# A change to a kernel

A Trainium2 kernel in raw Bass. Each change is traced through the code before it is run; then its result is given, and at the end why.

## The inputs

From the reference program:

~~~python
kernel_name = 'mk_decoder_preln_d1_seqx_r4_0e5453'
~~~

The reference program's inputs, by name, type and shape:

~~~text
x: float32 [8, 512, 256]
ctx_1024: float32 [8, 512, 256]
L0_attn_W_A: float32 [16, 256]
L0_attn_W_V: float32 [256, 256]
L0_attn_W_O: float32 [256, 256]
L0_attn_b_O: float32 [256]
L0_xattn_WK: float32 [256, 256]
L0_xattn_WV: float32 [256, 256]
L0_xattn_WQ: float32 [256, 256]
L0_ffn_router_w: float32 [256, 16]
L0_ffn_wg_r: float32 [16, 256, 64]
L0_ffn_wu_r: float32 [16, 256, 64]
L0_ffn_wd_r: float32 [16, 64, 256]
L0_ffn_wg_s: float32 [2, 256, 128]
L0_ffn_wu_s: float32 [2, 256, 128]
L0_ffn_wd_s: float32 [2, 128, 256]
~~~

## The kernel

This version passes the check below. Parts that the changes do not touch are left out, as marked.

~~~python
from contextlib import ExitStack
import concourse.bass as bass
from concourse import mybir
P = 128
ALU = mybir.AluOpType
ACT = mybir.ActivationFunctionType
AX = mybir.AxisListType
F32 = mybir.dt.float32
F16 = mybir.dt.float16
BF16 = mybir.dt.bfloat16
U32 = mybir.dt.uint32
I32 = mybir.dt.int32
B, S, E = 8, 512, 256
H, D = 16, 16
NE, MR = 16, 64
C = S // P
K2 = E // P
NSH = 2
PAIRS = NE * MR // P
MID = NSH + PAIRS
PAD = P
ZROW = PAD + S
EPS = 1e-5
NEG = -1e30
SLOTS = 3
X_H = 256.0
X_W = 64.0
X_Z = 4096.0
X_V = 16.0
X_MIX = 64.0
X_QK = 1024.0
X_Q = 256.0
X_VX = 16.0
X_P = 4096.0
X_MID = 16.0
TURNED = ["mix.0", "mix.1", "combT", "h2.0", "h2.1", "pt0", "pt1", "pt2", "pt3", "h3.0", "h3.1", "h1.0", "h1.1", "none"]
SCORE = ["z", "g0", "g1", "g2", "s0", "s1", "g3", "s2", "g4", "s3", "g5", "g6", "g7", "g8", "g9", "none"]
ROWS = (["logit", "v0", "v2", "u0", "o0", "o2", "u1", "u2", "u3", "u4", "p0", "u5", "p1", "u6", "p2", "u7"]
        + ["p3", "u8", "u9", "none"])
AHEAD = 3
CONTEXT_AT = {4: (3, (0, 1)), 5: (3, (2, 3)), 6: (4, (0, 1)), 7: (4, (2, 3)), 8: (5, (0, 1, 2, 3))}
SAME_PAIR = {5: 2, 6: 4, 7: 6}
CONTEXT_IN = {2: 6, 3: 7}
UNITS = 4
class Signal:
    def __init__(self, sem, per_round, before=0):
        self.sem, self.per_round, self.before = sem, per_round, before
    def at(self, n, count):
        return n * self.per_round + (count + self.before)
class Banks:
    def __init__(self, order, banks, ready, taken):
        assert len(order) % 2 == 0
        self.order, self.banks = order, banks
        self.reached = {}
        n = len(order)
        self.ready, self.taken = Signal(ready, n, n), Signal(taken, n, n)
    def bank(self, use):
        return self.banks[self.order.index(use) % 2]
    def is_ready(self, it, use):
        return self.ready.at(it, self.order.index(use) + 1)
    def was_ready(self, it, use):
        return self.ready.at(it, self.order.index(use) + 1 - len(self.order))
    def is_taken(self, it, use):
        return self.taken.at(it, self.order.index(use) + 1)
    def is_free(self, it, use):
        return self.taken.at(it, self.order.index(use) - 1)
    def reach(self, eng, signal, it, use=None):
        key = (id(eng), signal is self.ready)
        at = self.reached.get(key, 0)
        to = len(self.order) if use is None else self.order.index(use)
        if to > at:
            eng.wait_ge(signal.sem, signal.at(it, at))
            eng.sem_inc(signal.sem, to - at)
        self.reached[key] = 0 if use is None else to + 1
    def fill(self, pe, it, use):
        self.reach(pe, self.ready, it, use)
        pe.wait_ge(self.taken.sem, self.is_free(it, use))
    def take(self, dve, it, use):
        self.reach(dve, self.taken, it, use)
    def begin(self, eng, signal, use):
        eng.sem_inc(signal.sem, self.order.index(use))
        self.reached[(id(eng), signal is self.ready)] = self.order.index(use)
def three_passes(pe, out, stationary, moving, start, stop, **kw):
    pe.matmul(out, stationary[0], moving[0], start=start, stop=False, **kw)
    pe.matmul(out, stationary[0], moving[1], start=False, stop=False, **kw)
    return pe.matmul(out, stationary[1], moving[0], start=False, stop=stop, **kw)
def decoder_layer(nc, x, ctxT, wa, wv, wo, bo, wq, wk, wvx, rw, gu_s, wd_s, gu_r, wd_r, out):
    with ExitStack() as ctx:
        def sb(name, shape, dt=F32):
            return ctx.enter_context(nc.sbuf_tensor(name, shape, dt))
        def bank(name, shape=(P, 512), dt=F32):
            return ctx.enter_context(nc.psum_tensor(name, list(shape), dt))
        def sem(name):
            return ctx.enter_context(nc.semaphore(name))
        def sig(name, per_batch, before=0):
            return Signal(sem(name), per_batch, before)
# ... lines 97 to 106 left out
        NS, NR = 2 * NSH * P, 2 * PAIRS * P
# ... lines 108 to 184 left out
        EARLY, MIDDLE = names.index("wk") + 1, names.index("rw")
# ... lines 186 to 191 left out
        staged, at = {}, 0
        for name, _, _, k, n in loads:
            if name in borrowed:
                buffer, c = borrowed[name]
                flat = buffer[:, c:c + k * n // E].rearrange("p c e -> p (c e)")
            else:
                flat = stage[:, at:at + k * n]
                at += k * n
# ... lines 200 to 212 left out
        score = Banks(SCORE, [bank(f"score{k}") for k in range(2)], sem("score_ready"), sem("score_taken"))
        rows = Banks(ROWS, [bank(f"rows{k}") for k in range(2)], sem("rows_ready"), sem("rows_taken"))
        wide = bank("wide", [P, 2, 512])
        comb_dram = nc.dram_tensor("comb_scratch", [NE, S], F32, kind="Internal").ap()
        q_dram = nc.dram_tensor("q_scratch", [B, P, 2 * K2 * S], F16, kind="Internal").ap()
        v_dram = nc.dram_tensor("v_scratch", [B, P, 2 * C * E], F16, kind="Internal").ap()
        z_dram = nc.dram_tensor("z_scratch", [B, 2 * H, ZROW], F16, kind="Internal").ap()
# ... lines 220 to 277 left out
        y_ready = sig("y_ready", 1)
        y_taken = sig("y_taken", 1, 2)
        def hold(eng, signal, value):
            eng.wait_ge(signal.sem, value)
            eng.sem_inc(held[eng.engine], 1)
        def backwards(row):
            return row.rearrange("p (c t) -> p c t", t=P)[:, :, ::-1]
        def parts(t, *index):
            return [t[(slice(None), a, *index)] for a in range(2)]
        def iterations(eng, iteration, start=1):
            if start <= 0:
                iteration(0, True, False, False, True)
            if start <= 1:
                iteration(1, True, True, False, True)
            for it, c in CONTEXT_IN.items():
                iteration(it, True, True, True, True, c)
            with eng.Fori(2 + len(CONTEXT_IN), B - 1) as it:
                iteration(it, True, True, True, True)
            iteration(B - 1, True, True, True, False)
            iteration(B, False, True, True, False)
            iteration(B + 1, False, False, True, False)
        def context_unit(n, u, half):
            if u < K2:
                return pairs[n][0][:, half, u], X_Q / X_QK
            return (pairs[n][1][:, half, 2 * (u - K2):2 * (u - K2) + 2].rearrange("p c e -> p (c e)"), X_VX / X_W)
        block = ctx.enter_context(nc.Block())
        @block.sync
        def _(sp):
            def load_x(b):
                sp.wait_ge(h_ready[0].sem, h_ready[0].at(b, 0))
                sp.wait_ge(x_biased.sem, x_biased.at(b, 0))
                sp.dma_start(x_in[:], x[b].rearrange("(c p) e -> p c e", p=P)).then_inc(x_loaded.sem, 16)
            def load_context(n):
                if n >= 2:
                    sp.wait_ge(c_split.sem, c_split.at(n - 2 if n < B - 1 else n - 1, K2))
                sp.dma_start(cT_ins[n], ctxT[n].rearrange("(k p) s -> p k s", p=P)).then_inc(c_loaded[n], 16)
            def store_context(n):
                sp.wait_ge(ctx_taken.sem, ctx_taken.at(n, UNITS))
                for dram, buf, inner in ((q_dram, pairs[n][0], "p a k s -> p (a k s)"),
                                         (v_dram, pairs[n][1], "p a c e -> p (a c e)")):
                    sp.dma_start(dram[n], buf.rearrange(inner)).then_inc(ctx_stored[n], 16)
            def fetch_context(it, b):
                if isinstance(b, int):
                    sp.wait_ge(ctx_stored[b], 32)
                sp.wait_ge(rows.ready.sem, rows.is_ready(it, "p3"))
                sp.dma_start(qT[:].rearrange("p a k s -> p (a k s)"), q_dram[b]).then_inc(ctx_loaded.sem, 16)
                sp.dma_start(vx[:].rearrange("p a c e -> p (a c e)"), v_dram[b]).then_inc(ctx_loaded.sem, 16)
# ... lines 325 to 336 left out
            def iteration(it, f, m, d, n, c=None):
# ... lines 338 to 382 left out
                if d:
                    sp.wait_ge(y_taken.sem, y_taken.at(it - 2, 1))
                    sp.dma_start(out[it - 2].rearrange("(c p) e -> p c e", p=P), x_out[:]).then_inc(y_stored.sem, 16)
            iteration(0, True, False, False, True)
# ... lines 387 to 391 left out
        def _(pool):
# ... lines 393 to 408 left out
            def reciprocal_deviation(b, n):
                hold(pool, aggr_done[n], aggr_done[n].at(b, 1))
                pool.tensor_scalar(var_eps[n][:], mean_var[n][:, :, 1], EPS, X_H ** -2, ALU.add,
                                   ALU.mult).then_inc(eps_added[n].sem, 1)
                pool.wait_ge(eps_added[n].sem, eps_added[n].at(b, 1))
                pool.tensor_tensor(rstd[n][:], var_eps[n][:], minus_half[:], ALU.pow).then_inc(rstd_done[n].sem, 1)
            def part_mid(b, j):
                pool.wait_ge(mid_hi.sem, mid_hi.at(b, j + 1))
                pool.tensor_tensor(mid[:, 1, j % SLOTS], gated[:, j % SLOTS], mid[:, 0, j % SLOTS],
                                   ALU.subtract).then_inc(mid_split.sem, 1)
            def add_bias(b):
                pool.wait_ge(bo_loaded, 16)
                for c in range(C):
                    last = pool.tensor_tensor(x_bo[:, c], x_in[:, c], b_o[:], ALU.add)
                last.then_inc(x_biased.sem, 1)
            def part_context_columns(n):
                for k in range(K2):
                    pool.wait_ge(c_hi.sem, c_hi.at(n, k + 1))
                    pool.tensor_tensor(cTs[n % 2][:, 1, k], cT_ins[n][:, k], cTs[n % 2][:, 0, k],
                                       ALU.subtract).then_inc(c_split.sem, 1)
            def iteration(it, f, m, d, n, c=None):
# ... lines 430 to 460 left out
                for j in range(MID):
# ... lines 462 to 465 left out
                    if first and j in (0, 2):
                        part_context_columns(4 + j // 2)
                    if n and j == (4 if d else 5 if m else 1):
                        reciprocal_deviation(it + 1, 0)
                    if m and j == (8 if first else 6):
                        reciprocal_deviation(it - 1, 2)
            reciprocal_deviation(0, 0)
            iterations(pool, iteration, 0)
        @block.scalar
        def _(act):
            act.sem_inc(mix_taken.sem, 2)
            act.sem_inc(y_stored.sem, 16)
            def part_weights(some):
                for i in some:
                    n, k, at = pieces[i]
                    name, _, dst, _, _ = loads[n]
                    act.wait_ge(w_loaded[n], 16)
                    act.activation(dst[:, 0, k, at], staged[name][:, k, at], ACT.Copy, scale=X_W).then_inc(w_hi, 1)
            def part_product():
                for k in range(K2):
                    act.wait_ge(qk_product, k + 1)
                    act.activation(w_qk[:, 0, k], wide[:, k, 0:E], ACT.Copy,
                                   scale=X_QK / (X_W * X_W * 16)).then_inc(qk_hi, 1)
            def part_turned(it, b, dst, hi, use, scale=1.0, reverse=False):
                for k in range(K2):
                    act.wait_ge(turned.ready.sem, turned.is_ready(it, f"{use}.{k}"))
                    src = turned.bank(f"{use}.{k}")[:]
                    act.activation(dst[:, 0, k], backwards(src) if reverse else src, ACT.Copy,
                                   scale=scale).then_inc(hi.sem, 1)
            def take_mix(b, g):
                act.wait_ge(mix_ready.sem, mix_ready.at(b, g + 1))
                act.activation(mix[:, :, P * g:P * g + P].rearrange("p c (h d) -> p h c d", d=D),
                               wide[:, g].rearrange("p (h c d) -> p h c d", c=C, d=D),
                               ACT.Copy, scale=X_MIX / (X_Z * X_V)).then_inc(mix_taken.sem, 1)
            def part_values(it, b, c):
                act.wait_ge(rows.ready.sem, rows.is_ready(it, f"v{c}"))
                act.activation(val[:, 0, c:c + 2].rearrange("p c e -> p (c e)"), rows.bank(f"v{c}")[:], ACT.Copy,
                               scale=X_V / (X_H * X_W)).then_inc(val_hi.sem, 1)
            def part_context_columns(n):
                act.wait_ge(c_loaded[n], 16)
                if n >= 2:
                    act.wait_ge(ctx_ready.sem, ctx_ready.at(n - 2, UNITS))
                for k in range(K2):
                    act.activation(cTs[n % 2][:, 0, k], cT_ins[n][:, k], ACT.Copy).then_inc(c_hi.sem, 1)
            def part_context(n, units):
                if n in SAME_PAIR and 0 in units:
                    act.wait_ge(ctx_stored[SAME_PAIR[n]], 32)
                for u in units:
                    act.wait_ge(ctx_ready.sem, ctx_ready.at(n, u + 1))
                    dst, scale = context_unit(n, u, 0)
                    act.activation(dst, wide[:, u % 2], ACT.Copy, scale=scale).then_inc(ctx_hi.sem, 1)
            def exp_scores(it, b, c):
                act.wait_ge(score_maxed.sem, score_maxed.at(b, c + 1))
                n = P * (c + 1)
                act.activation(prob[:, c % 2, 0:n], score.bank(f"s{c}")[:, 0:n], ACT.Exp, bias=s_bias[:, c:c + 1],
                               scale=1 / (X_Q * X_H), accum_out=s_sum[:, c:c + 1]).then_inc(prob_ready.sem, 1)
            def part_prob(it, b, c):
                act.wait_ge(turned.ready.sem, turned.is_ready(it, f"pt{c}"))
                n = P * (c + 1)
                act.activation(probT[:, 0, c % 2, 0:n], turned.bank(f"pt{c}")[:, 0:n], ACT.Copy,
                               scale=X_P).then_inc(probT_hi.sem, 1)
            def tanh(it, b, j):
                act.wait_ge(mid_split.sem, mid_split.at(b, j + 1 - SLOTS))
                act.wait_ge(score.ready.sem, score.is_ready(it, f"g{j}"))
                act.activation(gated[:, j % SLOTS], score.bank(f"g{j}")[:], ACT.Tanh,
                               scale=0.5 / (X_H * X_W)).then_inc(tanh_done.sem, 1)
            def part_mid(b, j):
                act.wait_ge(gated_done.sem, gated_done.at(b, j + 1))
                act.activation(mid[:, 0, j % SLOTS], gated[:, j % SLOTS], ACT.Copy).then_inc(mid_hi.sem, 1)
            def iteration(it, f, m, d, n, c=None):
# ... lines 536 to 569 left out
                if c is not None:
                    part_context_columns(c)
                for j in range(AHEAD):
                    if c is not None and j == 1:
                        part_context(c, range(UNITS))
# ... lines 575 to 581 left out
                if m:
                    part_turned(it, it - 1, h2T, h2T_hi, "h2")
                    exp_scores(it, it - 1, 0)
                    exp_scores(it, it - 1, 1)
                for j in range(AHEAD, MID):
                    if d:
                        part_mid(it - 2, j - 1)
                        tanh(it, it - 2, j)
                    if m and j < C + AHEAD:
                        part_prob(it, it - 1, j - AHEAD)
                        if j - 1 < C:
                            exp_scores(it, it - 1, j - 1)
                    if first and j == AHEAD:
                        part_context_columns(4)
                    if first and j in CONTEXT_AT:
# ... lines 597 to 601 left out
                    part_turned(it, it - 1, h3T, h3T_hi, "h3")
                if d:
                    part_mid(it - 2, MID - 1)
                if n:
                    part_turned(it, it + 1, h1T, h1T_hi, "h1", reverse=True)
            part_weights(range(EARLY))
            part_turned(-1, 0, h1T, h1T_hi, "h1", reverse=True)
            part_product()
            part_weights(range(EARLY, MIDDLE))
            part_context_columns(0)
            iteration(0, True, False, False, True)
            iterations(act, iteration)
        @block.vector
        def _(dve):
            turned.begin(dve, turned.taken, "h1.0")
            for banks in (score, rows):
                dve.sem_inc(banks.taken.sem, len(banks.order))
            for n in range(3):
                dve.sem_inc(h_ready[n].sem, 1)
            dve.sem_inc(y_taken.sem, 2)
            def part_weights(some):
                for i in some:
                    n, k, at = pieces[i]
                    name, _, dst, _, _ = loads[n]
                    dve.wait_ge(w_hi, i + 1)
                    dve.scalar_tensor_tensor(dst[:, 1, k, at], staged[name][:, k, at], X_W, dst[:, 0, k, at],
                                             ALU.mult, ALU.subtract).then_inc(w_lo, 1)
            def part_product():
                for k in range(K2):
                    dve.wait_ge(qk_hi, k + 1)
                    dve.scalar_tensor_tensor(w_qk[:, 1, k], wide[:, k, 0:E], X_QK / (X_W * X_W * 16), w_qk[:, 0, k],
                                             ALU.mult, ALU.subtract).then_inc(qk_lo, 1)
            def statistics(n, src, blocks):
                for c in blocks:
                    last = dve.bn_stats(stats[n][:, c], src[:, c])
                return last
            def aggregate(b, n, last):
                last.then_inc(stats_done[n].sem, 1)
                hold(dve, stats_done[n], stats_done[n].at(b, 1))
                for c in range(C):
                    last = dve.bn_aggr(mean_var[n][:, c], stats[n][:, c])
                last.then_inc(aggr_done[n].sem, 1)
            def normalise(b, it, n, src, dst, first=False):
                if not first:
                    dve.wait_ge(turned.ready.sem, turned.was_ready(it, f"h{n + 1}.1"))
                dve.wait_ge(rstd_done[n].sem, rstd_done[n].at(b, 1))
                for c in range(C):
                    last = dve.tensor_scalar(dst[:, c], src[:, c], mean_var[n][:, c, 0:1], rstd[n][:, c:c + 1],
                                             ALU.subtract, ALU.mult)
                last.then_inc(h_ready[n].sem, 1)
            def part_turned(it, b, dst, hi, use, reverse=False):
                for k in range(K2):
                    turned.take(dve, it, f"{use}.{k}")
                    dve.wait_ge(hi.sem, hi.at(b, k + 1))
                    src = turned.bank(f"{use}.{k}")[:]
                    dve.tensor_tensor(dst[:, 1, k], backwards(src) if reverse else src, dst[:, 0, k],
                                      ALU.subtract).then_inc(turned.taken.sem, 1)
            def part_values(it, b, c):
                rows.take(dve, it, f"v{c}")
                dve.wait_ge(val_hi.sem, val_hi.at(b, c // 2 + 1))
                dve.scalar_tensor_tensor(val[:, 1, c:c + 2].rearrange("p c e -> p (c e)"), rows.bank(f"v{c}")[:],
                                         X_V / (X_H * X_W), val[:, 0, c:c + 2].rearrange("p c e -> p (c e)"),
                                         ALU.mult, ALU.subtract).then_inc(rows.taken.sem, 1)
            def part_context(n, units):
                for u in units:
                    dve.wait_ge(ctx_hi.sem, ctx_hi.at(n, u + 1))
                    hi, scale = context_unit(n, u, 0)
                    lo, _ = context_unit(n, u, 1)
                    dve.scalar_tensor_tensor(lo, wide[:, u % 2], scale, hi, ALU.mult,
                                             ALU.subtract).then_inc(ctx_taken.sem, 1)
            def score_max(it, b, c):
                score.take(dve, it, f"s{c}")
                dve.wait_ge(score.ready.sem, score.is_ready(it, f"s{c}"))
                dve.reduce_max(s_nmax[:, c:c + 1], score.bank(f"s{c}")[:, 0:P * (c + 1)], AX.X,
                               negate=True).then_inc(row_max.sem, 1)
                dve.wait_ge(row_max.sem, row_max.at(b, c + 1))
                dve.tensor_scalar(s_bias[:, c:c + 1], s_nmax[:, c:c + 1], 1 / (X_Q * X_H), None,
                                  ALU.mult).then_inc(score_maxed.sem, 1)
            def score_sum(it, b, c):
                dve.wait_ge(prob_ready.sem, prob_ready.at(b, c + 1))
                dve.tensor_scalar(s_scaled[:, c:c + 1], s_sum[:, c:c + 1], X_P * X_VX, None,
                                  ALU.mult).then_inc(prob_scaled.sem, 1)
                dve.wait_ge(prob_scaled.sem, prob_scaled.at(b, c + 1))
                dve.reciprocal(s_rsum[:, c:c + 1], s_scaled[:, c:c + 1]).then_inc(score.taken.sem, 1)
            def part_prob(it, b, c):
                turned.take(dve, it, f"pt{c}")
                dve.wait_ge(probT_hi.sem, probT_hi.at(b, c + 1))
                n = P * (c + 1)
                dve.scalar_tensor_tensor(probT[:, 1, c % 2, 0:n], turned.bank(f"pt{c}")[:, 0:n], X_P,
                                         probT[:, 0, c % 2, 0:n], ALU.mult, ALU.subtract).then_inc(turned.taken.sem, 1)
            def attended(it, c):
                rows.take(dve, it, f"p{c}")
                dve.wait_ge(score.taken.sem, score.is_taken(it, f"s{c}"))
                dve.wait_ge(rows.ready.sem, rows.is_ready(it, f"p{c}"))
                dve.scalar_tensor_tensor(x_res[:, c], rows.bank(f"p{c}")[:, 0:E], s_rsum[:, c:c + 1], x_res[:, c],
                                         ALU.mult, ALU.add).then_inc(rows.taken.sem, 1)
            def gate(it, b, j):
                to = gated[:, j % SLOTS]
                score.take(dve, it, f"g{j}")
                rows.take(dve, it, f"u{j}")
                dve.wait_ge(tanh_done.sem, tanh_done.at(b, j + 1))
                dve.scalar_tensor_tensor(to, to, 1.0, score.bank(f"g{j}")[:], ALU.add,
                                         ALU.mult).then_inc(score.taken.sem, 1)
                dve.wait_ge(score.taken.sem, score.is_taken(it, f"g{j}"))
                if j >= NSH:
                    loaded = comb_loaded[2 * (j - NSH) // PAIRS]
                    dve.wait_ge(loaded.sem, loaded.at(b, 32))
                    dve.tensor_tensor(to, to, comb_rows[:, j - NSH], ALU.mult).then_inc(opened.sem, 1)
                    dve.wait_ge(opened.sem, opened.at(b, j - NSH + 1))
                dve.wait_ge(rows.ready.sem, rows.is_ready(it, f"u{j}"))
                dve.scalar_tensor_tensor(to, to, X_MID / (2 * (X_H * X_W) ** 2), rows.bank(f"u{j}")[:], ALU.mult,
                                         ALU.mult).then_inc(rows.taken.sem, 1)
                dve.wait_ge(rows.taken.sem, rows.is_taken(it, f"u{j}"))
                dve.sem_inc(gated_done.sem, 1)
            def route(it, b):
                rows.take(dve, it, "logit")
                dve.wait_ge(rows.ready.sem, rows.is_ready(it, "logit"))
                dve.tensor_scalar(logit[:], rows.bank("logit")[:, 0:C * NE].rearrange("p (c e) -> p c e", c=C),
                                  1 / (X_H * X_W), None, ALU.mult).then_inc(rows.taken.sem, 1)
                hold(dve, rows.taken, rows.is_taken(it, "logit"))
                for c in range(C):
                    last = dve.max(top[:, c], logit[:, c])
                last.then_inc(topped.sem, 1)
                hold(dve, topped, topped.at(b, 1))
                for c in range(C):
                    last = dve.max_index(top_i[:, c], top[:, c], logit[:, c])
                last.then_inc(top_found.sem, 1)
                dve.tensor_tensor(e2_in[:], top[:, :, 1], top[:, :, 0], ALU.subtract).then_inc(shifted.sem, 1)
                dve.tensor_tensor(l_shift[:], logit[:], top[:, :, 0:1].to_broadcast([P, C, NE]),
                                  ALU.subtract).then_inc(shifted.sem, 1)
                dve.wait_ge(top_found.sem, top_found.at(b, 1))
                dve.tensor_copy(top_f[:], top_i[:, :, 0:2]).then_inc(weighed.sem, 1)
            def weigh(b):
                dve.wait_ge(l_exped.sem, l_exped.at(b, 2))
                dve.reduce_sum(l_sum[:], l_exp[:], AX.X).then_inc(weighed.sem, 1)
                dve.tensor_scalar(w_one[:], e2[:], 1.0, None, ALU.add).then_inc(weighed.sem, 1)
                dve.wait_ge(weighed.sem, weighed.at(b, 3))
                dve.scalar_tensor_tensor(w_den[:], l_sum[:], 1e-9, w_one[:], ALU.mult, ALU.add).then_inc(weighed.sem, 1)
                dve.wait_ge(weighed.sem, weighed.at(b, 4))
                dve.reciprocal(w_1[:], w_den[:]).then_inc(weighed.sem, 1)
                dve.wait_ge(weighed.sem, weighed.at(b, 5))
                dve.tensor_tensor(w_2[:], w_1[:], e2[:], ALU.mult).then_inc(weighed.sem, 1)
                dve.wait_ge(weighed.sem, weighed.at(b, 6))
                for c in range(C):
                    dve.tensor_scalar(comb1[:, c], expert_no[:], top_f[:, c, 0:1], w_1[:, c:c + 1],
                                      ALU.is_equal, ALU.mult)
                    last = dve.tensor_scalar(comb2[:, c], expert_no[:], top_f[:, c, 1:2], w_2[:, c:c + 1],
                                             ALU.is_equal, ALU.mult)
                last.then_inc(weighed.sem, 1)
                dve.wait_ge(weighed.sem, weighed.at(b, 7))
                dve.tensor_tensor(comb[:], comb1[:], comb2[:], ALU.add).then_inc(weighed.sem, 1)
            def take_comb(it):
                turned.take(dve, it, "combT")
                dve.wait_ge(turned.ready.sem, turned.is_ready(it, "combT"))
                dve.tensor_copy(combT[:], turned.bank("combT")[0:NE, :]).then_inc(turned.taken.sem, 1)
            def x_statistics(b):
                dve.wait_ge(x_loaded.sem, x_loaded.at(b, 16))
                aggregate(b, 0, statistics(0, x_in, range(C)))
            def iteration(it, f, m, d, n, c=None):
                first = f and m and not d
                if first:
                    part_context(1, (0, 1))
                    part_weights(range(10, 12))
                    part_context(1, (2, 3))
                    part_weights(range(12, len(pieces)))
                if f:
                    score.take(dve, it, "z")
                    dve.wait_ge(score.ready.sem, score.is_ready(it, "z"))
                    dve.reduce_max(z_nmax[:], score.bank("z")[0:H, :], AX.X, negate=True).then_inc(z_maxed.sem, 1)
                    dve.wait_ge(z_maxed.sem, z_maxed.at(it, 1))
                    dve.tensor_scalar(z_bias[:], z_nmax[:], D ** -0.5 / (X_H * X_W), None,
                                      ALU.mult).then_inc(z_maxed.sem, 1)
                if d:
                    route(it, it - 2)
                    if not m:
                        score.take(dve, it, "g0")
                        rows.take(dve, it, "u0")
                if f:
                    dve.wait_ge(z_exped.sem, z_exped.at(it, 1))
                    dve.reciprocal(z_rsum[:], z_sum[:]).then_inc(score.taken.sem, 1)
                if d:
                    weigh(it - 2)
                if f:
                    part_values(it, it, 0)
                if m:
                    part_turned(it, it - 1, mixT, mixT_hi, "mix")
                if f:
                    part_values(it, it, 2)
                if f and not m:
                    part_context(0, (0, 1))
                    x_statistics(1)
                    part_context(0, (2, 3))
                    normalise(1, 0, 0, x_in, h1)
                    part_weights(range(MIDDLE, 10))
                if d and m:
                    take_comb(it)
                if d:
                    gate(it, it - 2, 0)
                if m:
                    dve.wait_ge(x_biased.sem, x_biased.at(it - 1, 1))
                    dve.wait_ge(x_kept.sem, x_kept.at(it - 2, 1))
                    for k in range(0, C, 2):
                        rows.take(dve, it, f"o{k}")
                        dve.wait_ge(rows.ready.sem, rows.is_ready(it, f"o{k}"))
                        dve.scalar_tensor_tensor(x_res[:, k:k + 2],
                                                 rows.bank(f"o{k}")[:].rearrange("p (c e) -> p c e", c=2),
                                                 1 / (X_MIX * X_W), x_bo[:, k:k + 2], ALU.mult,
                                                 ALU.add).then_inc(rows.taken.sem, 1)
                        hold(dve, rows.taken, rows.is_taken(it, f"o{k}"))
                        last = statistics(1, x_res, range(k, k + 2))
                    aggregate(it - 1, 1, last)
                if d and not m:
                    take_comb(it)
                if c is not None:
                    part_context(c, range(UNITS))
                if d:
                    gate(it, it - 2, 1)
                if first:
                    part_context(2, (0, 1))
                if m:
                    normalise(it - 1, it, 1, x_res, h2)
                if first:
                    part_context(2, (2, 3))
                if d:
                    gate(it, it - 2, 2)
                if m:
                    part_turned(it, it - 1, h2T, h2T_hi, "h2")
                    for k in range(2):
                        score_max(it, it - 1, k)
                    for k in range(2):
                        score_sum(it, it - 1, k)
                for j in range(AHEAD, MID):
                    if d:
                        gate(it, it - 2, j)
                    if m:
                        at = j - AHEAD
                        if not d and at < C:
                            part_prob(it, it - 1, at)
                        if 0 <= at - 1 < C:
                            attended(it, at - 1)
                        if 0 <= at - 2 < C - 1:
                            hold(dve, rows.taken, rows.is_taken(it, f"p{at - 2}"))
                            statistics(2, x_res, [at - 2])
                        if d and at < C:
                            part_prob(it, it - 1, at)
                        if j - 1 < C:
                            score_max(it, it - 1, j - 1)
                            score_sum(it, it - 1, j - 1)
                        if at == C:
                            hold(dve, rows.taken, rows.is_taken(it, "p3"))
                            aggregate(it - 1, 2, statistics(2, x_res, [C - 1]))
                        if at == C + 1:
                            normalise(it - 1, it, 2, x_res, h3)
                    if first and j in CONTEXT_AT:
                        part_context(*CONTEXT_AT[j])
                    if n and m:
                        if j == 5:
                            x_statistics(it + 1)
                        if j == C + AHEAD:
                            normalise(it + 1, it, 0, x_in, h1)
                if not d:
                    for banks in (score, rows):
                        banks.reach(dve, banks.taken, it)
                if m:
                    part_turned(it, it - 1, h3T, h3T_hi, "h3")
                if n:
                    part_turned(it, it + 1, h1T, h1T_hi, "h1", reverse=True)
                if d:
                    dve.wait_ge(x_kept.sem, x_kept.at(it - 2, 1))
                    dve.wait_ge(y_ready.sem, y_ready.at(it - 2, 1))
                    for g in range(2):
                        last = dve.scalar_tensor_tensor(
                            x_out[:, 2 * g:2 * g + 2], wide[:, g].rearrange("p (c e) -> p c e", c=2),
                            1 / (X_MID * X_W), x_out[:, 2 * g:2 * g + 2], ALU.mult, ALU.add)
                    last.then_inc(y_taken.sem, 1)
                for banks in (turned, score, rows) if d else (turned,):
                    banks.reach(dve, banks.taken, it)
            x_statistics(0)
            part_weights(range(2))
            normalise(0, -1, 0, x_in, h1, first=True)
            part_weights(range(2, EARLY))
            part_turned(-1, 0, h1T, h1T_hi, "h1", reverse=True)
            turned.reach(dve, turned.taken, -1)
            part_product()
            part_weights(range(EARLY, MIDDLE))
            iteration(0, True, False, False, True)
            iterations(dve, iteration)
        @block.tensor
        def _(pe):
            turned.begin(pe, turned.ready, "h1.0")
            for banks in (score, rows):
                pe.sem_inc(banks.ready.sem, len(banks.order))
            pe.wait_ge(const_made, 9)
            def turn(it, use, src):
                for k in range(K2):
                    turned.fill(pe, it, f"{use}.{k}")
                    for c in range(C):
                        last = pe.transpose(turned.bank(f"{use}.{k}")[:, P * c:P * c + P], src[:, c, P * k:P * k + P],
                                            ident[:])
                    last.then_inc(turned.ready.sem, 1)
            def project(it, use, src, w):
                rows.fill(pe, it, use)
                for c in range(2):
                    at = P * (int(use[-1]) + c)
                    for k in range(K2):
                        last = three_passes(pe, rows.bank(use)[:, E * c:E * c + E], parts(src, k, slice(at, at + P)),
                                            parts(w, k, slice(None)), start=(k == 0), stop=(k == K2 - 1))
                last.then_inc(rows.ready.sem, 1)
            def context(n, units):
                if 0 in units:
                    pe.wait_ge(c_split.sem, c_split.at(n, K2))
                for u in units:
                    if ctx_taken.at(n, u - 1) > 0:
                        pe.wait_ge(ctx_taken.sem, ctx_taken.at(n, u - 1))
                    for c in range(2):
                        for k in range(K2):
                            if u < K2:
                                if c:
                                    continue
                                last = three_passes(pe, wide[:, u], parts(w_qk, k, slice(P * u, P * u + P)),
                                                    parts(cTs[n % 2], k, slice(None)), start=(k == 0),
                                                    stop=(k == K2 - 1))
                            else:
                                at = P * (2 * (u - K2) + c)
                                last = three_passes(pe, wide[:, u % 2, E * c:E * c + E],
                                                    parts(cTs[n % 2], k, slice(at, at + P)),
                                                    parts(w_vx, k, slice(None)), start=(k == 0), stop=(k == K2 - 1))
                    last.then_inc(ctx_ready.sem, 1)
            def toeplitz(it, b, g):
                if g == 0:
                    pe.wait_ge(toep_loaded.sem, toep_loaded.at(b, 32))
                    pe.wait_ge(rows.taken.sem, rows.is_taken(it - 1, "v2"))
                    pe.wait_ge(y_taken.sem, y_taken.at(b, -1))
                for n in range(H // 2):
                    head = H // 2 * g + n
                    acc = wide[:, g, C * D * n:C * D * (n + 1)].rearrange("p (c d) -> p c d", c=C)
                    for delta in range(C):
                        last = three_passes(pe, acc[:, delta:C, :], parts(toep, head, slice(P * delta, P * delta + P)),
                                            parts(val, slice(0, C - delta), slice(D * head, D * head + D)),
                                            start=(delta == 0), stop=(delta == C - 1), skip_group_check=True)
                last.then_inc(mix_ready.sem, 1)
            def scores(it, c):
                n = P * (c + 1)
                to = score.bank(f"s{c}")
                score.fill(pe, it, f"s{c}")
                for k in range(K2):
                    three_passes(pe, to[:, 0:n], parts(qT, k, slice(P * c, P * c + P)), parts(h2T, k, slice(0, n)),
                                 start=(k == 0), stop=False, skip_group_check=True)
                pe.matmul(to[:, n - P:n], ident16[:], future[:], start=False, stop=True,
                          skip_group_check=True).then_inc(score.ready.sem, 1)
            def turn_probs(it, b, c):
                turned.fill(pe, it, f"pt{c}")
                pe.wait_ge(prob_ready.sem, prob_ready.at(b, c + 1))
                for t in range(c + 1):
                    last = pe.transpose(turned.bank(f"pt{c}")[:, P * t:P * t + P], prob[:, c % 2, P * t:P * t + P],
                                        ident[:])
                last.then_inc(turned.ready.sem, 1)
            def attend(it, c):
                rows.fill(pe, it, f"p{c}")
                pe.wait_ge(turned.taken.sem, turned.is_taken(it, f"pt{c}"))
                for t in range(c + 1):
                    last = three_passes(pe, rows.bank(f"p{c}")[:, 0:E], parts(probT, c % 2, slice(P * t, P * t + P)),
                                        parts(vx, t, slice(None)), start=(t == 0), stop=(t == c))
                last.then_inc(rows.ready.sem, 1)
            def gate_up(it, j):
                halves = ((0, score, f"g{j}"), (P, rows, f"u{j}"))
                for at, banks, use in halves[::-1] if j == AHEAD else halves:
                    banks.fill(pe, it, use)
                    for k in range(K2):
                        last = three_passes(pe, banks.bank(use)[:],
                                            parts(w_gu, k, slice(2 * P * j + at, 2 * P * j + at + P)),
                                            parts(h3T, k, slice(None)), start=(k == 0), stop=(k == K2 - 1))
                    last.then_inc(banks.ready.sem, 1)
            def turn_comb(it):
                turned.fill(pe, it, "combT")
                pe.wait_ge(weighed.sem, weighed.at(it - 2, 8))
                for c in range(C):
                    last = pe.transpose(turned.bank("combT")[0:NE, P * c:P * c + P], comb[:, c], ident[:])
                last.then_inc(turned.ready.sem, 1)
            def down(b, j):
                pe.wait_ge(mid_split.sem, mid_split.at(b, j + 1))
                for c in range(C):
                    last = three_passes(pe, wide[:, c // 2, E * (c % 2):E * (c % 2) + E],
                                        parts(mid, j % SLOTS, slice(P * c, P * c + P)), parts(w_d, j, slice(None)),
                                        start=(j == 0 and c % 2 == 0), stop=(j == MID - 1), skip_group_check=True)
                if j == MID - 1:
                    last.then_inc(y_ready.sem, 1)
            def iteration(it, f, m, d, n, c=None):
                first = f and m and not d
                if d:
                    rows.fill(pe, it, "logit")
                    pe.wait_ge(turned.taken.sem, turned.is_taken(it - 1, "h3.1"))
                    for q in range(C):
                        for k in range(K2):
                            last = three_passes(pe, rows.bank("logit")[:, NE * q:NE * q + NE],
                                                parts(h3T, k, slice(P * q, P * q + P)), parts(w_r, k, slice(None)),
                                                start=(k == 0), stop=(k == K2 - 1))
                    last.then_inc(rows.ready.sem, 1)
                if f:
                    score.fill(pe, it, "z")
                    pe.wait_ge(turned.taken.sem, turned.is_taken(it - 1, "h1.1"))
                    for k in range(K2):
                        last = three_passes(pe, score.bank("z")[0:H, :], parts(w_a, k, slice(None)),
                                            parts(h1T, k, slice(None)), start=(k == 0), stop=(k == K2 - 1))
                    last.then_inc(score.ready.sem, 1)
                if m:
                    pe.wait_ge(ctx_taken.sem, ctx_taken.at(1 if first else 5 if c == 6 else 6 if c == 7 else B - 1, UNITS))
                    toeplitz(it, it - 1, 0)
                    toeplitz(it, it - 1, 1)
                if f:
                    project(it, "v0", h1T, w_v)
                if m:
                    pe.wait_ge(mix_taken.sem, mix_taken.at(it - 1, 2))
                    turn(it, "mix", mix)
                if f:
                    project(it, "v2", h1T, w_v)
                if f and not m:
                    context(0, range(UNITS))
                if d and m:
                    turn_comb(it)
                if d:
                    gate_up(it, 0)
                if m:
                    pe.wait_ge(turned.taken.sem, turned.is_taken(it, "mix.1"))
                    project(it, "o0", mixT, w_o)
                    project(it, "o2", mixT, w_o)
                if d and not m:
                    turn_comb(it)
                if c is not None:
                    context(c, range(UNITS))
                if d:
                    gate_up(it, 1)
                if d and m:
                    if c is not None:
                        pe.wait_ge(ctx_taken.sem, ctx_taken.at(c, UNITS))
                    down(it - 2, 0)
                if d:
                    gate_up(it, 2)
                if d and not m:
                    pe.wait_ge(y_taken.sem, y_taken.at(it - 2, 0))
                    down(it - 2, 0)
                if first:
                    context(2, range(UNITS))
                if m:
                    pe.wait_ge(h_ready[1].sem, h_ready[1].at(it - 1, 1))
                    turn(it, "h2", h2)
                if d and m:
                    down(it - 2, 1)
                if m:
                    pe.wait_ge(ctx_loaded.sem, ctx_loaded.at(it - 1, 0))
                    if first:
                        pe.wait_ge(ctx_taken.sem, ctx_taken.at(0, UNITS))
                    pe.wait_ge(turned.taken.sem, turned.is_taken(it, "h2.1"))
                    scores(it, 0)
                    scores(it, 1)
                for j in range(AHEAD, MID):
                    if d:
                        gate_up(it, j)
                    if m:
                        at = j - AHEAD
                        if d and 0 <= at - 1 < C:
                            attend(it, at - 1)
                        if at < C:
                            turn_probs(it, it - 1, at)
                        if j - 1 < C:
                            scores(it, j - 1)
                        if not d and 0 <= at - 1 < C:
                            attend(it, at - 1)
                    if first and j in CONTEXT_AT:
                        context(*CONTEXT_AT[j])
                    if d and m and j <= C:
                        down(it - 2, j - 1)
                    if d and (not m or j > C + 1):
                        down(it - 2, j - 2)
                if m:
                    pe.wait_ge(h_ready[2].sem, h_ready[2].at(it - 1, 1))
                    turn(it, "h3", h3)
                if d:
                    down(it - 2, MID - 2)
                if n:
                    pe.wait_ge(h_ready[0].sem, h_ready[0].at(it + 1, 1))
                    turn(it, "h1", h1)
                if d:
                    down(it - 2, MID - 1)
                if f and not m:
                    context(1, range(UNITS))
                for banks in (turned, score, rows):
                    banks.reach(pe, banks.ready, it)
            pe.wait_ge(h_ready[0].sem, h_ready[0].at(0, 1))
            turn(-1, "h1", h1)
            turned.reach(pe, turned.ready, -1)
            pe.wait_ge(w_lo, EARLY)
            for n in range(K2):
                for k in range(K2):
                    last = three_passes(pe, wide[:, n, 0:E], parts(w_q, k, slice(P * n, P * n + P)),
                                        parts(w_k, k, slice(None)), start=(k == 0), stop=(k == K2 - 1))
                last.then_inc(qk_product, 1)
            pe.wait_ge(w_lo, MIDDLE)
            pe.wait_ge(qk_lo, 2)
            iteration(0, True, False, False, True)
            iteration(1, True, True, False, True)
            pe.wait_ge(w_lo, len(pieces))
            for it, c in CONTEXT_IN.items():
                iteration(it, True, True, True, True, c)
            with pe.Fori(2 + len(CONTEXT_IN), B - 1) as it:
                iteration(it, True, True, True, True)
            iteration(B - 1, True, True, True, False)
            iteration(B, False, True, True, False)
            iteration(B + 1, False, False, True, False)
def kernel(x, ctx_1024, L0_attn_W_A, L0_attn_W_V, L0_attn_W_O, L0_attn_b_O, L0_xattn_WK, L0_xattn_WV,
           L0_xattn_WQ, L0_ffn_router_w, L0_ffn_wg_r, L0_ffn_wu_r, L0_ffn_wd_r, L0_ffn_wg_s, L0_ffn_wu_s,
           L0_ffn_wd_s):
    import numpy as np
    import concourse.bacc as bacc
    from concourse.bass_utils import run_bass_kernel_spmd
    def gate_up_columns(g, u):
        n, d, m = g.shape
        g, u = (np.transpose(np.asarray(w), (1, 0, 2)).reshape(d, n * m // P, 1, P) for w in (g, u))
        return np.ascontiguousarray(np.concatenate([g, u], axis=2).reshape(d, 2 * n * m))
    arrays = {
        "x": np.asarray(x),
        "ctxT": np.ascontiguousarray(np.transpose(np.asarray(ctx_1024), (0, 2, 1))),
        "wa": np.ascontiguousarray(np.asarray(L0_attn_W_A).T),
        "wv": np.ascontiguousarray(np.asarray(L0_attn_W_V).T),
        "wo": np.ascontiguousarray(np.asarray(L0_attn_W_O).T),
        "bo": np.asarray(L0_attn_b_O),
        "wq": np.ascontiguousarray(np.asarray(L0_xattn_WQ).T),
        "wk": np.ascontiguousarray(np.asarray(L0_xattn_WK).T),
        "wvx": np.asarray(L0_xattn_WV),
        "rw": np.asarray(L0_ffn_router_w),
        "gu_s": gate_up_columns(L0_ffn_wg_s, L0_ffn_wu_s),
        "wd_s": np.asarray(L0_ffn_wd_s).reshape(-1, E),
        "gu_r": gate_up_columns(L0_ffn_wg_r, L0_ffn_wu_r),
        "wd_r": np.asarray(L0_ffn_wd_r).reshape(-1, E),
    }
    nc = bacc.Bacc("TRN2", target_bir_lowering=False, num_devices=1)
    args = [nc.dram_tensor(f"in_{n}", a.shape, mybir.dt.from_np(a.dtype), kind="ExternalInput").ap()
            for n, a in arrays.items()]
    out = nc.dram_tensor("out_0", (B, S, E), F32, kind="ExternalOutput").ap()
    decoder_layer(nc, *args, out)
    r = run_bass_kernel_spmd(nc, [{f"in_{n}": a for n, a in arrays.items()}], core_ids=[0])
    return r.results[0]["out_0"]
~~~

## The check

Each version is built for the chip and then run in the instruction-level simulator with its race detector on. The run must end, and the outputs must be finite and agree with the reference within bounds. A version can fail by a data race, a semaphore race, a deadlock, NaN or inf, wrong values, a read of memory that it has not written, or a refusal by the build. The simulator fills memory that was never written with NaN and refuses most reads of bytes that still belong to an earlier tile.

## Change 1, to the kernel above

~~~diff
--- before.py
+++ after.py
@@ -779,6 +779,10 @@
                 if f:
                     dve.wait_ge(z_exped.sem, z_exped.at(it, 1))
                     dve.reciprocal(z_rsum[:], z_sum[:]).then_inc(score.taken.sem, 1)
+                if d and not m:
+                    gate(it, it - 2, 0)
+                    score.take(dve, it, "g1")
+                    rows.take(dve, it, "u1")
                 if d:
                     weigh(it - 2)
                 if f:
@@ -793,9 +797,9 @@
                     part_context(0, (2, 3))
                     normalise(1, 0, 0, x_in, h1)
                     part_weights(range(MIDDLE, 10))
+                if d:
+                    take_comb(it)
                 if d and m:
-                    take_comb(it)
-                if d:
                     gate(it, it - 2, 0)
                 if m:
                     dve.wait_ge(x_biased.sem, x_biased.at(it - 1, 1))
@@ -810,8 +814,6 @@
                         hold(dve, rows.taken, rows.is_taken(it, f"o{k}"))
                         last = statistics(1, x_res, range(k, k + 2))
                     aggregate(it - 1, 1, last)
-                if d and not m:
-                    take_comb(it)
                 if c is not None:
                     part_context(c, range(UNITS))
                 if d:
@@ -1025,12 +1027,14 @@
                     pe.wait_ge(turned.taken.sem, turned.is_taken(it, "mix.1"))
                     project(it, "o0", mixT, w_o)
                     project(it, "o2", mixT, w_o)
+                if c is not None:
+                    context(c, range(UNITS))
+                if d:
+                    gate_up(it, 1)
                 if d and not m:
                     turn_comb(it)
-                if c is not None:
-                    context(c, range(UNITS))
-                if d:
-                    gate_up(it, 1)
+                    pe.wait_ge(y_taken.sem, y_taken.at(it - 2, 0))
+                    down(it - 2, 0)
                 if d and m:
                     if c is not None:
                         pe.wait_ge(ctx_taken.sem, ctx_taken.at(c, UNITS))
@@ -1038,8 +1042,7 @@
                 if d:
                     gate_up(it, 2)
                 if d and not m:
-                    pe.wait_ge(y_taken.sem, y_taken.at(it - 2, 0))
-                    down(it - 2, 0)
+                    down(it - 2, 1)
                 if first:
                     context(2, range(UNITS))
                 if m:
@@ -1071,7 +1074,7 @@
                         context(*CONTEXT_AT[j])
                     if d and m and j <= C:
                         down(it - 2, j - 1)
-                    if d and (not m or j > C + 1):
+                    if d and j > (C + 1 if m else AHEAD):
                         down(it - 2, j - 2)
                 if m:
                     pe.wait_ge(h_ready[2].sem, h_ready[2].at(it - 1, 1))
~~~

### Trace

1. The hunks, in the diff's order.
- DVE: for `d and not m`, `gate(it, it - 2, 0)` goes before `weigh`, followed by takes of `g1` and `u1` (score, rows, `gated` slot 0).
- DVE: `take_comb` becomes `if d`, and the later `gate 0` becomes `if d and m`.
- DVE: the late `if d and not m: take_comb` goes.
- PE: `context(c)` and `gate_up(1)` move above the `not m` `turn_comb`; the `y_taken` wait and `down(0)` (`wide`, `mid`) follow it.
- PE: after `gate_up(2)`, `down(0)` becomes `down(1)`.
- PE loop: the `not m` `down(j - 2)` now needs `j > AHEAD`.

2. Which trips change? `d and not m` occurs only in `iteration(B + 1, False, False, True, False)`, so it=9 and b=7. For `d and m`, `take_comb` then `gate 0` keep their places. On PE, `context(c)` and `gate_up(1)` keep their order, and `j > C + 1` is as before.

3. Is each unit done exactly once at it=9? MID = 2 + 16*64/128 = 10. Downs: 0 after `turn_comb`, 1 after `gate_up(2)`, none at j=3, 2 at j=4, through 7 at j=9, then `MID - 2` = 8 and 9. Gates: 0 early, 1, 2, then 3 to 9. `take_comb` runs once. The counts agree.

4. Bank bookkeeping for score. `score.take(g0)` skips `z` and leaves reached = 2. `gate(0)` takes `g0` again: to = 1 is not above 2, so nothing is added, and reached stays 2. After its increment the round count is 2. `score.take(g1)`: index 2 is not above 2, so no increment. `gate(1)` later repeats the take, with reached at 3, harmlessly.

5. Rows: logit 0, v0 1, v2 2, u0 3, o0 4, o2 5, u1 6. `rows.take(u0)` waits for count 1 and adds 2. `gate(0)` makes the count 4. `rows.take(u1)` sees reached = 4 and to = 6, waits for 4, then adds 2. All earlier increments are in by that wait, so no wait can be met by a different mix. `gate(1)` repeats it with no increment.

6. Can PE reach `turn_comb` now that `gate_up(1)` precedes it? `g1` needs taken count 1, already given by the `z` skip. `u1` needs `is_free` = 5. That comes from the new `rows.take(u1)`, which follows `gate(0)` and precedes `weigh`. `gate(0)` needs `gate_up(0)` and `tanh(0)`, neither behind `weigh` on PE. Had the take stayed in `gate(1)`, DVE would sit in `take_comb` while PE waited for `u1`; the added lines close that.

7. `turn_comb`: fill of `combT` (index 2) needs turned taken count 1. `take_comb` calls `turned.take` first, adding 2 for `mix.0` and `mix.1`, before it waits for ready. PE also waits `weighed.at(7, 8)`, which `weigh` gives after `l_exped`. `route` still issues `shifted` before `gate(0)`, so the ACT exponentials have their inputs.

8. Does `down(0)` before `gate_up(2)` close a cycle? It waits `mid_split.at(7, 1)`: Pool after ACT `part_mid(0)` after `gated_done`, raised at the end of `gate(0)`. ACT must issue `part_mid(0)` before `tanh(2)`. Those ACT lines (575 to 581) are left out. The printed PE order for `d and m` already places `down(0)` between `gate_up(1)` and `gate_up(2)`, which requires that ACT order there; whether ACT differs when `m` is false is unseen.

9. `down(1)` before `gate_up(3)`: it needs `gate(1)`, which follows `take_comb`; j=1 is below NSH, so it needs no `comb_rows`. The printed ACT loop begins j=3 with `part_mid(2)` before `tanh(3)`, so part 1 does not wait on `gate_up(3)`.

10. Bank supply further on: `g2` needs count 2 (g0), `u2` needs 6, both given before `gate(1)`. `g3` (index 6) needs 5; `take(g3)` in `gate(3)` adds the skip of `s0`, `s1` after `gate(2)`. `gate(2)` needs `gate_up(2)` and comb rows, both independent of `gate_up(3)`.

11. Reuse of `mid` slots: `part_mid(j)` overwrites the slot read by `down(j - 3)`. It follows `gate_up(j)`'s completion. Now `down(0)` is issued before `gate_up(3)`, `down(1)` before `gate_up(4)`, `down(2)` (j=4) before `gate_up(5)`, and `down(6)` before `gate_up(9)`. The Trainium skill states that matmuls complete in program order, so the reads are over.

12. `wide`: `down(0)` still follows `y_taken.at(7, 0)` = 9, which is 2 initial plus batches 0 to 6, so the old sums have been read. `down(0)` is the only start and precedes `down(1)`; `turn_comb` writes a different bank.

13. Forecast: a pass. The riskiest access is the earlier `u1` fill ahead of `turn_comb`, closed by `rows.take(dve, it, "u1")` before `weigh`. The remaining doubt is the unseen ACT order in step 8, which would give a deadlock.

Verdict before the run: it passes the check (chance of passing: 88 in 100).

### Result

The version passed the check. It also gave the right result on a Trainium2 chip.

## Why change 1 passed

A near version deadlocked:

~~~text
DeadlockException: Deadlock detected!
simulate(): machine quiescent with 28 timeline(s) still parked — deadlock:
  core 0 I-1507: parked on SemWait { wait: SyncWait { sync_type: semaphore, id: 197, ant_name: Some("gated_done"), wait_mode: sem_ge_imm, wait_value: Some(72), wait_reg: None }, receive_overhead_ns: 8 }
  core 0 I-282: parked on SemWait { wait: SyncWait { sync_type: semaphore, id: 101, ant_name: Some("turned_taken"), wait_mode: sem_ge_imm, wait_value: Some(143), wait_reg: None }, receive_overhead_ns: 0 }
[cut]
~~~

From that version to this one:

~~~diff
--- before.py
+++ after.py
@@ -782,4 +782,6 @@
                 if d and not m:
                     gate(it, it - 2, 0)
+                    score.take(dve, it, "g1")
+                    rows.take(dve, it, "u1")
                 if d:
                     weigh(it - 2)
~~~

The change puts `gate_up(it, 1)` ahead of `turn_comb(it)` on PE for `d and not m`, which occurs only at it=9. After `g1`, `gate_up` fills `u1`, and that fill waits for `rows.is_free`: index 6, so a taken count of 5 in the round. On DVE `logit` gives 1, the early `rows.take(dve, it, "u0")` adds 2, and `gate(0)` makes 4. The skip of `o0` and `o2` adds 2 more, giving 6, and it now comes from `rows.take(dve, it, "u1")` before `weigh` and `take_comb`.

The near version lacks that line. There the skip would come only from `gate(1)`, which follows `take_comb` on DVE; `take_comb` waits for PE's `turn_comb`, which stands behind the `u1` fill. PE needs 5 and sees 4: a cycle. The message fits: `gated_done` 72 is 7*10+2, ACT waiting for `gate(1)`, and `turned_taken` 143 is 14+9*14+3, `combT` taken. The parked entries of PE and DVE are cut, so their pair is likely, not named. In the kernel before the change `turn_comb` came before `gate_up(1)`, which protected it. `score.take(dve, it, "g1")` adds nothing: `g1` needs 1, already given. The rule is in the code, in `Banks.is_free` and `reach`.

The trace in hindsight. Step 6 decided it, with the counts of step 5: `u1` needs 5, `gate(0)` leaves 4, and the take before `weigh` gives 6. It also named the deadlock that would follow without that line, which the near version's run shows. Step 8 rested on left-out ACT lines (575 to 581). The pass settles that the ACT order allows `down(0)` before `gate_up(2)` in the simulator; the near message agrees, since a wait for `gated_done` 72 likely means `part_mid(0)` was already past. The chip's right result is its own run.

To carry over. When a PE fill of a two-bank rotation moves ahead of work that DVE waits for, count the taken signal its `is_free` needs, including increments for skipped uses, and check that DVE gives them before that wait.
